# First attention's softmax denominators moved to the transposed-sum path, its last-head context buffers re-homed, and the final weight loads of the second attention re-spaced

A Trainium2 kernel in raw Bass for eight cores, reviewed for correctness before it was run.

## The reference

~~~python
import numpy as np
import jax
import jax.numpy as jnp
def _softmax(x, axis=-1):
    return jax.nn.softmax(x, axis=axis)
def _gelu(x):
    return jax.nn.gelu(x, approximate=True)
def _silu(x):
    return jax.nn.silu(x)
def _sigmoid(x):
    return jax.nn.sigmoid(x)
def _layernorm(x, axis=-1, eps=1e-5):
    m = jnp.mean(x, axis=axis, keepdims=True)
    v = jnp.var(x, axis=axis, keepdims=True)
    return (x - m) / jnp.sqrt(v + eps)
def _scatter_add(tgt, idx, src, axis=0):
    return tgt.at[idx].add(src)
def _segment_sum(src, seg, n):
    return jax.ops.segment_sum(src, seg, n)
kernel_name = 'mk_seq_postln_d1_jaxref_2048_37e4fd'
def setup_inputs(seed: int = 0):
    np.random.seed(seed)
    _w = jnp.asarray
    def _L0_attn_setup():
        import jax, jax.numpy as jnp
        import numpy as np
        D_MODEL = 2048
        HEADS = 16
        HEAD_DIM = D_MODEL // HEADS
        key = jax.random.key(seed)
        k1, k2, k3 = jax.random.split(key, 3)
        B, S = (1, 2048)
        x = jax.random.normal(k1, (B, S, D_MODEL), dtype=jnp.float32)
        Wqkv_w = jax.random.normal(k2, (D_MODEL + 2 * HEAD_DIM, D_MODEL), dtype=jnp.float32) * D_MODEL ** (-0.5)
        Wqkv_b = jnp.zeros((D_MODEL + 2 * HEAD_DIM,), dtype=jnp.float32)
        out_w = jax.random.normal(k3, (D_MODEL, D_MODEL), dtype=jnp.float32) * D_MODEL ** (-0.5)
        out_b = jnp.zeros((D_MODEL,), dtype=jnp.float32)
        return {'x': x, 'Wqkv_w': Wqkv_w, 'Wqkv_b': Wqkv_b, 'out_w': out_w, 'out_b': out_b}
    _L0_attn_in = _L0_attn_setup()
    def _L0_ffn_setup():
        import jax, jax.numpy as jnp
        import numpy as np
        N_HEAD = 16
        N_EMBD = 2048
        R = 8
        HEAD_DIM = N_EMBD // N_HEAD
        D_STD = HEAD_DIM - R
        THRESHOLD = 0.1
        B, T = (4, 1024)
        key = jax.random.key(seed)
        k1, k2, k3, k4, k5 = jax.random.split(key, 5)
        fused_dim = 2 * N_HEAD * D_STD + N_EMBD + 2 * N_HEAD * R
        x = jax.random.normal(k1, (B, T, N_EMBD), dtype=jnp.float32)
        Wa = jax.random.normal(k2, (N_EMBD, fused_dim), dtype=jnp.float32) * 0.02
        Wp = jax.random.normal(k3, (N_EMBD, N_EMBD), dtype=jnp.float32) * 0.02
        w_std = jax.random.uniform(k4, (N_HEAD,), dtype=jnp.float32, minval=0.3, maxval=0.7)
        w_rec = jax.random.uniform(k5, (N_HEAD,), dtype=jnp.float32)
        return {'x': x, 'Wa': Wa, 'Wp': Wp, 'w_std': w_std, 'w_rec': w_rec}
    _L0_ffn_in = _L0_ffn_setup()
    _d = {
        "L0_attn_x": _L0_attn_in["x"],
        "L0_attn_Wqkv_w": _L0_attn_in["Wqkv_w"],
        "L0_attn_Wqkv_b": _L0_attn_in["Wqkv_b"],
        "L0_attn_out_w": _L0_attn_in["out_w"],
        "L0_attn_out_b": _L0_attn_in["out_b"],
        "L0_ffn_Wa": _L0_ffn_in["Wa"],
        "L0_ffn_Wp": _L0_ffn_in["Wp"],
        "L0_ffn_w_std": _L0_ffn_in["w_std"],
        "L0_ffn_w_rec": _L0_ffn_in["w_rec"],
    }
    _x0 = _d["L0_attn_x"]
    _d["L0_attn_x"] = jax.random.normal(jax.random.fold_in(jax.random.key(seed), 1), (8, 2048, 2048), dtype=_x0.dtype)
    del _x0
    return _d
def reference(L0_attn_x, L0_attn_Wqkv_w, L0_attn_Wqkv_b, L0_attn_out_w, L0_attn_out_b, L0_ffn_Wa, L0_ffn_Wp, L0_ffn_w_std, L0_ffn_w_rec):
    def _L0_attn_ref(x, Wqkv_w, Wqkv_b, out_w, out_b):
        import jax, jax.numpy as jnp
        import numpy as np
        D_MODEL = 2048
        HEADS = 16
        HEAD_DIM = D_MODEL // HEADS
        B, S, _ = x.shape
        qkv = jnp.einsum('bsd,ed->bse', x, Wqkv_w) + Wqkv_b
        q = qkv[..., :D_MODEL]
        k = qkv[..., D_MODEL:D_MODEL + HEAD_DIM]
        v = qkv[..., D_MODEL + HEAD_DIM:]
        q = q.reshape(B, S, HEADS, HEAD_DIM)
        scale = 1.0 / np.sqrt(HEAD_DIM)
        scores = jnp.einsum('bqhd,bkd->bhqk', q, k) * scale
        min_val = jnp.finfo(scores.dtype).min
        causal = jnp.tril(jnp.ones((S, S), dtype=bool))
        scores = jnp.where(causal[None, None], scores, min_val)
        attn = jax.nn.softmax(scores, axis=-1)
        ctx = jnp.einsum('bhqk,bkd->bqhd', attn, v)
        ctx = ctx.reshape(B, S, D_MODEL)
        out = jnp.einsum('bsd,ed->bse', ctx, out_w) + out_b
        return out
    def _L0_ffn_ref(x, Wa, Wp, w_std, w_rec):
        import jax, jax.numpy as jnp
        import numpy as np
        N_HEAD = 16
        N_EMBD = 2048
        R = 8
        HEAD_DIM = N_EMBD // N_HEAD
        D_STD = HEAD_DIM - R
        THRESHOLD = 0.1
        B, T = (4, 1024)
        Bx, Tx, C = x.shape
        H, D, Ds, r = (N_HEAD, HEAD_DIM, D_STD, R)
        s_std = jnp.sqrt(jnp.clip(w_std, 1e-08, None))
        s_rec = jnp.sqrt(jnp.clip(w_rec, 1e-08, None))
        col_scale = jnp.concatenate([jnp.repeat(s_std, Ds), jnp.repeat(s_std, Ds), jnp.ones((C,), dtype=x.dtype), jnp.repeat(s_rec, r), jnp.repeat(s_rec, r)])
        Wb = Wa * col_scale[None, :]
        fused = x @ Wb
        q_std_end = H * Ds
        k_std_end = q_std_end + H * Ds
        v_end = k_std_end + C
        q_low_end = v_end + H * r
        def heads(t, d):
            return t.reshape(Bx, Tx, H, d).transpose(0, 2, 1, 3)
        Q_std = heads(fused[..., :q_std_end], Ds)
        K_std = heads(fused[..., q_std_end:k_std_end], Ds)
        V = heads(fused[..., k_std_end:v_end], D)
        Q_low = heads(fused[..., v_end:q_low_end], r)
        K_low = heads(fused[..., q_low_end:], r)
        use_ra = (w_rec > THRESHOLD)[None, :, None, None]
        q_tail = jnp.where(use_ra, K_low, Q_low)
        k_tail = jnp.where(use_ra, Q_low, K_low)
        Qf = jnp.concatenate([Q_std, q_tail], axis=-1)
        Kf = jnp.concatenate([K_std, k_tail], axis=-1)
        scale = 1.0 / jnp.sqrt(jnp.asarray(D, dtype=x.dtype))
        scores = jnp.einsum('bhtd,bhsd->bhts', Qf, Kf) * scale
        causal = jnp.tril(jnp.ones((Tx, Tx), dtype=bool))
        scores = jnp.where(causal[None, None], scores, jnp.finfo(scores.dtype).min)
        attn = jax.nn.softmax(scores, axis=-1)
        out = jnp.einsum('bhts,bhsd->bhtd', attn, V)
        y = out.transpose(0, 2, 1, 3).reshape(Bx, Tx, C)
        return y @ Wp
    x = L0_attn_x
    x = _layernorm(x + _L0_attn_ref(x, L0_attn_Wqkv_w, L0_attn_Wqkv_b, L0_attn_out_w, L0_attn_out_b), axis=-1)
    x = _layernorm(x + _L0_ffn_ref(x, L0_ffn_Wa, L0_ffn_Wp, L0_ffn_w_std, L0_ffn_w_rec), axis=-1)
    return x
~~~

## The kernel before

This version passed the check below.

Parts that the change does not touch are left out, as marked.

~~~python
import math
import contextlib
from collections import deque
import numpy as np
import concourse.bass as bass
import concourse.mybir as mybir
from concourse.bass_utils import run_bass_kernel_spmd
F32 = mybir.dt.float32
BF16 = mybir.dt.bfloat16
AF = mybir.ActivationFunctionType
ALU = mybir.AluOpType
AX = mybir.AxisListType
S = 2048
D = 2048
H = 16
NCH = D // 128
NJ = S // 128
NW = S // 512
ISQ = 1.0 / math.sqrt(128.0)
EPS = 1e-5
ENGINES = ("tensor", "vector", "scalar", "gpsimd", "sync")
CONST0 = 16928
# ... lines 23 to 27 left out
class Prog:
# ... lines 29 to 37 left out
    def do(self, eng, fn, waits=(), inc=None, inc_by=1):
# ... lines 39 to 52 left out
        return tokv
    def pe(self, fn, waits=(), inc=True):
        return self.do("tensor", fn, waits=waits, inc="mm" if inc else None)
    def ve(self, fn, waits=()):
        return self.do("vector", fn, waits=waits, inc="ve")
    def ac(self, fn, waits=()):
        return self.do("scalar", fn, waits=waits, inc="ac")
    def gp(self, fn, waits=()):
        return self.do("gpsimd", fn, waits=waits, inc="gp")
    def dma(self, eng, sem, out_ap, in_ap, waits=(), **kw):
        def fn(e, out_ap=out_ap, in_ap=in_ap, kw=kw):
            return e.dma_start(out_ap, in_ap, **kw)
        return self.do(eng, fn, waits=waits, inc=sem, inc_by=16)
    def emit(self):
        nc = self.nc
        with contextlib.ExitStack() as es:
            handles = {n: es.enter_context(nc.semaphore(n)) for n in self.counts}
            with nc.Block() as block:
                for eng_name in ENGINES:
# ... lines 72 to 74 left out
                    def body(eng, items=items):
                        waited = {}
                        for fn, waits, inc, inc_by in items:
                            for (sname, val) in waits:
                                if waited.get(sname, 0) < val:
                                    eng.wait_ge(handles[sname], val)
                                    waited[sname] = val
# ... lines 82 to 93 left out
STEPS = head_steps()
NST = len(STEPS)
WIN_END = [max(i for i, s in enumerate(STEPS) if s[0] == w) for w in range(NW)]
WIN_BEG = [min(i for i, s in enumerate(STEPS) if s[0] == w) for w in range(NW)]
# ... lines 98 to 103 left out
def build_program():
    nc = bass.Bass("TRN2", target_bir_lowering=False)
    x_d = nc.dram_tensor("x", [S, D], F32, kind="ExternalInput")
    xT_d = nc.dram_tensor("xT", [NW, 128, NCH, 512], F32, kind="ExternalInput")
    wq_d = nc.dram_tensor("wq", [18, 128, NCH * 128], F32, kind="ExternalInput")
    bqk_d = nc.dram_tensor("bqk", [128, 18], F32, kind="ExternalInput")
    wo_d = nc.dram_tensor("wo", [4, H, 128, 512], F32, kind="ExternalInput")
    bo_d = nc.dram_tensor("bo", [128, D], F32, kind="ExternalInput")
    wqk_d = nc.dram_tensor("wqk", [H, 2, 128, NCH * 128], F32, kind="ExternalInput")
    wv_d = nc.dram_tensor("wv", [H // 2, 128, NCH * 256], F32, kind="ExternalInput")
    wp_d = nc.dram_tensor("wp", [4, H, 128, 512], F32, kind="ExternalInput")
    csel_d = nc.dram_tensor("csel", [128, H], F32, kind="ExternalInput")
    wrec_d = nc.dram_tensor("wrecb", [128, H], F32, kind="ExternalInput")
    out_d = nc.dram_tensor("out", [S, D], F32, kind="ExternalOutput")
    x2_d = nc.dram_tensor("x2_res", [S, D], F32, kind="Internal")
    rr_d = nc.dram_tensor("rr_res", [2 * H, NW, 512], F32, kind="Internal")
    P = Prog(nc)
# ... lines 121 to 132 left out
    bqs = const("bqs", [128, H], F32)
    strip = const("strip", [128, 240], BF16)
    csel = const("csel_sb", [128, H], F32)
    wrecb = const("wrec_sb", [128, H], F32)
# ... lines 137 to 146 left out
    mbias = [const(f"mbias{i}", [128, 1], F32) for i in range(2)]
    lsum = [const(f"lsum{i}", [128, 1], F32) for i in range(2)]
    lsq = [const(f"lsq{i}", [128, 1], F32) for i in range(2)]
    lnm = [const(f"lnm{i}", [128, 1], F32) for i in range(2)]
    lms = [const(f"lms{i}", [128, 1], F32) for i in range(2)]
    lvar = [const(f"lvar{i}", [128, 1], F32) for i in range(2)]
    lrec = [const(f"lrec{i}", [128, 1], F32) for i in range(2)]
    linv = [const(f"linv{i}", [128, 1], F32) for i in range(2)]
    bufA = at("bufA", [128, H * S], BF16, A0)
    bufB = at("bufB", [128, H * S], BF16, B0)
    ws = [at(f"ws{i}", [128, NCH * 128], BF16, WS0 + 4096 * i) for i in range(3)]
    wk1 = at("wk1", [128, NCH * 128], BF16, WV0)
    wv1 = at("wv1", [128, NCH * 128], BF16, WV0 + 4096)
    wv2 = at("wv2", [128, NCH * 256], BF16, WV0)
    def row(name, off, cols, dt):
        return at(name, [128, cols], dt, X0 + off)
    kT = row("kT", 0, S, BF16)
    v1 = row("v1", 4096, S, BF16)
    q1 = [row(f"q1_{i}", 8192 + 4096 * i, S, BF16) for i in range(2)]
    pt1 = [row(f"pt1_{i}", 16384 + 2048 * i, 1024, BF16) for i in range(4)]
    acc1 = row("acc1", 32768, 1024, F32)
    hi1 = [row("hi1_0", 36864, 512, BF16), row("hi1_1", 24576, 512, BF16)]
    lo1 = [row("lo1_0", 37888, 512, BF16), row("lo1_1", 25600, 512, BF16)]
    f1 = [row(f"f1_{i}", 26624 + 2048 * i, 512, F32) for i in range(2)]
    cf1 = [row(f"cf1_{i}", 38912 + 2048 * i, 512, F32) for i in range(5)]
    cf1.append(row("cf1_5", 55296, 512, F32))
    rb1 = [row(f"rb1_{i}", 49152 + 2048 * i, 512, F32) for i in range(2)]
    rb1.append(row("rb1_2", 30720, 512, F32))
    r41 = row("r41", 53248, 512, F32)
    zs = [row(f"z{i}", 8192 * i, D, F32) for i in range(4)]
    x2bf = [row(f"x2bf{i}", 32768 + 4096 * i, D, BF16) for i in range(2)]
    sqs = row("sqs", 40960, 512, F32)
    bo = at("bo_sb", [128, D], F32, WV0)
    k2 = [row("k2_0", 0, S, BF16), row("k2_1", 20480, S, BF16)]
    q2 = [row("q2_0", 4096, S, BF16), row("q2_1", 24576, S, BF16)]
    v2 = [row(f"v2_{i}", 8192 + 4096 * i, S, BF16) for i in range(3)]
    pt2 = [row(f"pt2_{i}", 28672 + 2048 * i, 1024, BF16) for i in range(4)]
    acc2 = row("acc2", 36864, 1024, F32)
    tr2 = row("tr2", 40960, 512, F32)
    f2 = [row(f"f2_{i}", 38912 - 2048 * i, 512, F32) for i in range(2)]
    cf2 = [row(f"cf2_{i}", 43008 + 2048 * i, 512, F32) for i in range(5)]
    rb2 = [row("rb2", 53248, 512, F32)]
    r42 = row("r42", 55296, 512, F32)
    rl2 = [row(f"rl2_{i}", o, 512, F32) for i, o in enumerate((0, 2048, 12288, 14336))]
    root = contextlib.ExitStack()
    def ps(name, cols):
        return root.enter_context(nc.psum_tensor(name, [128, cols], F32))
    s_ps = [ps("s_ps0", 1024), ps("s_ps1", 1024)]
    pj = [ps("pj0", 512), ps("pj1", 512)]
    c_ps = ps("c_ps", 512)
    l_ps = ps("l_ps", 512)
    banks = [pj[0][:, :], pj[1][:, :], s_ps[0][:, 0:512], s_ps[0][:, 512:1024],
             s_ps[1][:, 0:512], s_ps[1][:, 512:1024], c_ps[:, :], l_ps[:, :]]
    bank_free = [None] * 8
    pj_free = [None, None]
    pj_turn = [0]
# ... lines 203 to 241 left out
    t0 = P.ve(lambda v: v.memset(strip[:, :], 0.0))
    tok_strip = P.ve(lambda v: v.memset(strip[:, 112:128], 1.0), waits=[t0])
    tok_bqs = P.ve(lambda v: v.tensor_scalar_mul(bqs[:, :], bqk[:, 0:H], ISQ), waits=tok_small)
    t0 = P.ve(lambda v: v.tensor_scalar_max(csel[:, :], csel[:, :], 1e-8), waits=[tok_cs])
    tok_m01 = P.ve(lambda v: v.tensor_single_scalar(m01[:, :], wrecb[:, :], 0.1, ALU.is_gt),
                   waits=[tok_wr])
    tok_ck = P.ac(lambda s: s.activation(colk[:, :], csel[:, :], AF.Sqrt), waits=[t0])
    tok_cq = P.ac(lambda s: s.mul(colq[:, :], colk[:, :], ISQ), waits=[tok_ck])
    spare = const("spare", [128, 1], F32)
    def load_exp():
        P.ac(lambda s: s.activation(spare[:, :], colk[:, 0:1], AF.Exp), waits=[tok_cq])
    load_exp()
    def gen_proj(lhs, rhs, waits_of, evac, free_after=None):
# ... lines 255 to 271 left out
    class Att:
        def __init__(self, tag, row0, kbuf, qbuf, vbuf, ctx, pt, acc, fold, fold_out, hi, lo,
                     cf, rb, rb_own, r4, split_at, l_at, r_at, bc_at, norm_at, turned=None,
                     cf_last=None):
# ... lines 276 to 339 left out
        def shift(self, h):
# ... lines 341 to 347 left out
            self.mb_ok[h] = P.ve(lambda v: v.reduce_max(mbias[e][:, :], pj[b][:, 0:128],
                                                        axis=AX.X, negate=True),
                                 waits=[tm, self.exp_tok.get((h - 1) * NST - 1)])
            pj_free[b] = self.mb_ok[h]
        def scores(self, g):
# ... lines 353 to 358 left out
            pcs = pieces(w, kind, chunk)
            def mm(t):
                last = None
                for (c, q0, o, n) in pcs:
                    last = t.matmul(sp[:, o:o + n], k[:, c * 128:(c + 1) * 128],
                                    q[:, w * 512 + q0:w * 512 + q0 + n], start=True, stop=True)
                return last
            self.s_tok[g] = P.pe(mm, waits=[self.q_ok[(h, w)], self.k_ok[(h, chunk // 4)],
                                            self.exp_tok.get(g - 2)] +
                                 ([bank_free[2 + 2 * (g % 2)], bank_free[3 + 2 * (g % 2)]]
# ... lines 369 to 372 left out
            b = g % 4
            pt = self.pt[b]
            self.exp_tok[g] = P.ac(lambda s: s.activation(pt[:, 0:n], sp[:, 0:n], AF.Exp,
                                                          bias=mbias[h % 2][:, :]),
                                   waits=[self.s_tok[g], self.mb_ok[h], self.pt_pe[b],
                                          self.pt_ve[b]] + (self.first_pt if g < 4 else []))
            ok = self.exp_tok[g]
            if kind != "full":
                step = pcs[1][2]
                blk = pt[:, 0:2 * step].rearrange("p (b n) -> p b n", b=2)[:, :, 0:128]
                ok = P.gp(lambda g_: g_.affine_select(
                    out=blk, in_=blk, pattern=[[0, 2], [1, 128]], compare_op=ALU.is_ge,
                    fill=0.0, base=0, channel_multiplier=-1), waits=[ok])
            self.p_ok[g] = ok
        def sources(self, w):
            if self.fold_out:
                return (self.fold[0][:, :], 0) if w == 0 else (self.fold[1][:, :], 1)
            return (self.acc[:, 512:1024], 0) if w == 0 else (self.acc[:, 0:512], 1)
        def sums(self, g):
            h, i = g // NST, g % NST
            if h == H - 1:
                return
            w, kind, chunk = STEPS[i]
            acc = self.acc
            pt = self.pt[g % 4]
            ok = self.p_ok[g]
            first = WIN_BEG[w]
            src, _ = self.sources(w)
            if w == 0:
                if kind == "a":
                    t1 = P.ve(lambda v: v.tensor_copy(src, pt[:, 0:512]),
                              waits=[ok, self.src_read[0]] +
                              ([] if self.fold_out else [self.fold_ok[NW - 1]]))
                    t = P.ve(lambda v: v.tensor_add(src[:, 128:512], src[:, 128:512],
                                                    pt[:, 512:896]), waits=[t1])
                    self.w0_ok = t
                else:
                    t1 = P.ve(lambda v: v.tensor_add(src[:, 256:512], src[:, 256:512],
                                                     pt[:, 0:256]), waits=[ok, self.w0_ok])
                    t = P.ve(lambda v: v.tensor_add(src[:, 384:512], src[:, 384:512],
                                                    pt[:, 256:384]), waits=[t1])
                    self.fold_ok[0] = t
                self.pt_ve[g % 4] = t
                return
            if i == first:
                self.first_tile = (pt, g % 4)
                return
            if i == first + 1:
                p0, b0 = self.first_tile
                t = P.ve(lambda v: v.tensor_add(acc[:, :], p0[:, :], pt[:, :]),
                         waits=[ok, self.p_ok[g - 1], self.fold_ok[w - 1] if w > 1 else
                                self.fold_ok[NW - 1]] +
                         ([] if self.fold_out else self.src_read))
                self.pt_ve[b0] = t
            elif kind == "full":
                t = P.ve(lambda v: v.tensor_add(acc[:, :], acc[:, :], pt[:, :]),
                         waits=[ok, self.acc_ok])
            elif kind == "a":
                P.ve(lambda v: v.tensor_add(acc[:, 0:512], acc[:, 0:512], pt[:, 0:512]),
                     waits=[ok, self.acc_ok])
                t = P.ve(lambda v: v.tensor_add(acc[:, 640:1024], acc[:, 640:1024],
                                                pt[:, 512:896]))
            else:
                P.ve(lambda v: v.tensor_add(acc[:, 256:512], acc[:, 256:512], pt[:, 0:256]),
                     waits=[ok, self.acc_ok])
                t = P.ve(lambda v: v.tensor_add(acc[:, 896:1024], acc[:, 896:1024],
                                                pt[:, 256:384]))
            self.acc_ok = t
            self.pt_ve[g % 4] = t
            if i == WIN_END[w]:
                self.fold_ok[w] = P.ve(lambda v: v.tensor_add(src, acc[:, 0:512],
                                                              acc[:, 512:1024]),
                                       waits=[t] + ([self.src_read[1]] if self.fold_out else []))
        def split_hi(self, w):
            src, _ = self.sources(w)
            hi = self.hi[w % len(self.hi)]
            self.hi_ok[w] = P.ac(lambda s: s.copy(hi[:, :], src),
                                 waits=[self.fold_ok[w], self.hl_free[w % len(self.hi)]])
        def split_lo(self, w):
            src, n = self.sources(w)
            hi, lo = self.hi[w % len(self.hi)], self.lo[w % len(self.hi)]
            self.lo_ok[w] = P.ve(lambda v: v.tensor_sub(lo[:, :], src, hi[:, :]),
                                 waits=[self.hi_ok[w], self.fold_ok[w],
                                        self.hl_free[w % len(self.hi)]])
            self.src_read[n] = self.lo_ok[w]
        def turn(self, w):
            src, n = self.sources(w)
            tr = self.turned
            t = P.ve(lambda v: v.transpose(tr[:, :], src), waits=[self.fold_ok[w], self.turn_ok])
            self.src_read[n] = t
            self.turn_ok = P.ve(lambda v: v.reduce_sum(
                l4[:, 16 * w:16 * w + 16], tr[:, :].rearrange("p (b k) -> p b k", k=32),
                axis=AX.X), waits=[t, self.l4_ok])
            if w == NW - 1:
                t = P.ve(lambda v: v.tensor_copy(l4hi[:, :], l4[:, :]),
                         waits=[self.turn_ok, self.hl_free[0]])
                self.l4_ok = P.ve(lambda v: v.tensor_sub(l4lo[:, :], l4[:, :], l4hi[:, :]),
                                  waits=[t])
        def lsum_turned(self, h):
            def mm(t):
                t.matmul(l_ps[0:64, 0:32], l4hi[:, :], quads[:, :], start=True, stop=False)
                return t.matmul(l_ps[0:64, 0:32], l4lo[:, :], quads[:, :], start=False, stop=True)
            self.l_tok[h] = P.pe(mm, waits=[self.l4_ok, tok_quads, self.r_tok.get(h - 1), bank_free[7]])
            self.hl_free[0] = self.l_tok[h]
        def lsum(self, h, w):
            hi, lo = self.hi[w % len(self.hi)], self.lo[w % len(self.hi)]
            def mm(t):
                last = None
                for half in (0, 1):
                    n = 2 * w + half
                    band = strip[:, 112 - 16 * n:240 - 16 * n]
                    for src in (hi, lo):
                        last = t.matmul(l_ps[:, 0:256], band, src[:, half * 256:half * 256 + 256],
                                        start=(n == 0 and src is hi),
                                        stop=(n == 2 * NW - 1 and src is lo))
                return last
            self.l_tok[h] = P.pe(mm, waits=[self.hi_ok[w], self.lo_ok[w], tok_strip] +
                                 ([self.r_tok.get(h - 1), bank_free[7]] if w == 0 else []))
            self.hl_free[w % len(self.hi)] = self.l_tok[h]
        def recip(self, h):
            if self.turned:
                self.r_tok[h] = P.ve(lambda v: v.reciprocal(self.r4[0:64, 0:32],
                                                            l_ps[0:64, 0:32]),
                                     waits=[self.l_tok[h], self.ro_tok.get(h - 1)])
                self.ro_tok[h] = P.dma(
                    "sync", f"{self.tag}ro",
                    rr_d[self.row0 + h, :, :].rearrange("w (b c) -> (w b) c", c=32),
                    self.r4[0:64, 0:32], waits=[self.r_tok[h]])
                return
            self.r_tok[h] = P.ve(lambda v: v.reciprocal(self.r4[:, 0:256], l_ps[:, 0:256]),
                                 waits=[self.l_tok[h], self.ro_tok.get(h - 1)])
            self.ro_tok[h] = P.dma(
                "sync", f"{self.tag}ro",
                rr_d[self.row0 + h, :, :].rearrange("w (a c) -> (w a) c", a=2),
                self.r4[0:128:16, 0:256], waits=[self.r_tok[h]])
        def rbuf(self, h, w):
            if h == H - 1:
                return self.fold[w % 2], None
            if h == H - 2 and self.rb_own:
                return self.rb_own[w], None
            n = (h * NW + w) % len(self.rb)
            return self.rb[n], n
        def cbuf(self, h, w):
            if h == H - 1 and self.cf_last[w] is not None:
                return self.cf_last[w], None
            m = (h * NW + w) % len(self.cf)
            return self.cf[m], m
        def bcast(self, h, w):
            rb, n = self.rbuf(h, w)
            free = self.rb_own_free if n is None else [self.rb_free[n]]
            self.rb_ok[(h, w)] = P.dma("sync", f"{self.tag}bc{w}", rb[:, :],
                                       rr_d[self.row0 + h, w:w + 1, :].broadcast_to([128, 512]),
                                       waits=[self.ro_tok[h]] + free)
        def norm(self, h, w):
            rb, n = self.rbuf(h, w)
            cf, m = self.cbuf(h, w)
            t = P.ve(lambda v: v.tensor_mul(self.ctx[:, h * S + w * 512:h * S + (w + 1) * 512],
                                            cf[:, :], rb[:, :]),
                     waits=[self.rb_ok[(h, w)], self.cf_ok[(h, w)]] + self.ctx_guard)
            if n is not None:
                self.rb_free[n] = t
            if m is not None:
                self.cf_free[m] = t
            self.norm_tok[(h, w)] = t
        def last_sums(self, g):
            h, i = g // NST, g % NST
            w, kind, chunk = STEPS[i]
            pt = self.pt[g % 4]
            pcs = pieces(w, kind, chunk)
            beg, end = i == WIN_BEG[w], i == WIN_END[w]
            b = (w + 1) % 2
            ones = strip[:, 112:113].broadcast_to([128, 128])
            def mm(t):
                last = None
                for n_, (c, q0, o, n) in enumerate(pcs):
                    last = t.matmul(pj[b][:, q0:q0 + n], ones, pt[:, o:o + n],
                                    start=(beg and n_ == 0), stop=(end and n_ == 1))
                return last
            t = P.pe(mm, waits=[self.p_ok[g], tok_strip] + ([pj_free[b]] if beg else []))
            if end:
                rb = self.fold[w % 2]
                self.rb_ok[(h, w)] = P.ve(
                    lambda v: v.reciprocal(rb[:, :], pj[b][:, :]),
                    waits=[t, self.norm_tok[(h, w - 2)] if w > 1 else None] + self.src_read)
                pj_free[b] = self.rb_ok[(h, w)]
        def values(self, g):
            h, i = g // NST, g % NST
            w, kind, chunk = STEPS[i]
            pt = self.pt[g % 4]
            pcs = pieces(w, kind, chunk)
            beg, end = i == WIN_BEG[w], i == WIN_END[w]
            def mm(t):
                last = None
                for n_, (c, q0, o, n) in enumerate(pcs):
                    last = t.matmul(c_ps[:, q0:q0 + n], self.vbuf(h)[:, c * 128:(c + 1) * 128],
                                    pt[:, o:o + n], start=(beg and n_ == 0),
                                    stop=(end and n_ == 1))
                return last
            if h == H - 1:
                self.last_sums(g)
            t = P.pe(mm, waits=[self.p_ok[g], self.v_ok[(h, chunk)], self.v_ok[(h, chunk + 1)]] +
                     ([self.c_free, bank_free[6]] if beg else []))
            self.pt_pe[g % 4] = t
            self.pv_done[h] = t
            if end:
                cf, m = self.cbuf(h, w)
                free = [self.cf_free[m]] if m is not None else \
                    [self.turn_ok, self.norm_tok[(H - 3, NW - 1)]]
                self.c_free = P.ac(lambda s: s.copy(cf[:, :], c_ps[:, :]),
                                   waits=[t] + free)
                self.cf_ok[(h, w)] = self.c_free
                if h == H - 1:
                    self.norm(h, w)
        def plan(self):
            out = {}
            def put(g, what, h, w=None):
                out.setdefault(g, []).append((what, h, w))
            for h in range(H - 1):
                g0, g1 = h * NST, (h + 1) * NST
                for w in range(NW):
                    put(g0 + self.split_at[w], "split", h, w)
                    if self.turned is None or w == NW - 1:
                        put(g0 + self.l_at[w], "lsum", h, w)
                    put(g1 + self.norm_at[w], "norm", h, w)
                    own = self.rb_own and h == H - 2
                    put(g1 + (self.bc_at[0] if own else self.bc_at[w]), "bcast", h, w)
                put(g1 + self.r_at, "recip", h)
            return out
        def add_up(self, g, n, todo):
            for what, hh, w in todo:
                if what == "split" and not self.turned:
                    self.split_hi(w)
            if g + 1 < n:
                self.sums(g + 1)
            for what, hh, w in todo:
                if what == "split":
                    (self.turn if self.turned else self.split_lo)(w)
        def run(self, target):
            n = H * NST
            plan = self.plan()
            self.scores(0)
            self.sums(0)
            for g in range(n):
                h, i = g // NST, g % NST
                if g + 1 < n:
                    self.scores(g + 1)
                if g in self.at_step:
                    self.at_step[g](self.exp_tok[g])
                todo = plan.get(g, [])
                if not self.turned:
                    self.add_up(g, n, todo)
                for what, hh, w in todo:
                    if what == "recip":
                        self.recip(hh)
                for what, hh, w in todo:
                    if what == "norm":
                        self.norm(hh, w)
                for what, hh, w in todo:
                    if what == "bcast":
                        self.bcast(hh, w)
                self.feed(target(h, i))
                if self.turned:
                    self.add_up(g, n, todo)
                if g > 0:
                    self.values(g - 1)
                for what, hh, w in todo:
                    if what == "lsum" and not self.turned:
                        self.lsum(hh, w)
                    elif what == "lsum":
                        self.lsum_turned(hh)
            self.values(n - 1)
    at1 = Att("a1", 0, lambda h: kT, lambda h: q1[h % 2], lambda h: v1, bufA, pt1, acc1, f1,
              True, hi1, lo1, cf1, rb1, None, r41, (3, 7, 13, 21), (8, 10, 15, 23), 4,
              (6, 7, 8, 12), (10, 12, 14, 16))
    def xt(c, w):
        return bufB[:, (w * NCH + c) * 512:(w * NCH + c + 1) * 512]
    def load_ws(n, src, tok_free):
        ws_tok[n % 3] = P.dma("gpsimd", f"ws{n % 3}", ws[n % 3][:, :], src, waits=[tok_free])
    wo_tok, wp_tok = [], []
    xt_end, x2_end = [None], [None]
    def load_big(buf, src, ew, waits):
        return P.dma("gpsimd", f"big{ew}",
                     buf[:, ew * H * 512:(ew + 1) * H * 512].rearrange("p (h e) -> p h e", h=H),
                     src[ew, :, :, :].rearrange("h p e -> p h e"), waits=waits)
    def idle(n):
        for _ in range(n):
            yield 1.0
    def early_tile(att, ctx, wbuf, w_tok):
        for h in range(H):
            def mm(t, h=h):
                return t.matmul(l_ps[:, :], ctx[:, h * S:h * S + 128],
                                wbuf[:, h * 512:(h + 1) * 512], start=(h == 0),
                                stop=(h == H - 1))
            att.tile = P.pe(mm, waits=[w_tok[0], att.norm_tok[(h, 0)], att.r_tok[H - 2]],
                            inc=(h == H - 1))
            yield 1.0
    def q1_group(h, w):
        wt = ws[h % 3]
        lw = ws_tok[h % 3]
        def evac(b, tok):
            at1.q_ok[(h, w)] = P.ac(lambda s: s.activation(
                q1[h % 2][:, w * 512:(w + 1) * 512], b[:, :], AF.Identity,
                bias=bqs[:, h:h + 1], scale=ISQ),
                waits=[tok, tok_bqs, at1.s_done.get((h - 2, w))])
            return at1.q_ok[(h, w)]
        def after(tok):
            if w == 0 and h == H - 1:
                wo_tok.append(load_big(bufB, wo_d, 0, [tok]))
            if w == NW - 1 and h + 3 < H:
# ... lines 682 to 726 left out
    def turn_v(w):
        b = sets[w % 2][1]
        def mm(t):
            last = None
            for j in range(4):
                last = t.matmul(b[:, j * 128:(j + 1) * 128], vt[w][:, j * 128:(j + 1) * 128],
                                ident[:, :], start=True, stop=True)
            return last
        t = P.pe(mm, waits=[vt_ok[w], tok_ident])
        at1.first_pt = [t]
        t = P.ve(lambda v: v.tensor_copy(v1[:, w * 512:(w + 1) * 512], b), waits=[t])
# ... lines 738 to 782 left out
    ztok = [None] * 4
    tok_bo = P.dma("sync", "bo", bo[:, :], bo_d[:, :], waits=[kv_end[0], at1.v_ok[(0, NJ - 1)]])
    at1.at_step[(H - 2) * NST + 13] = lambda tok: wo_tok.append(
        load_big(bufB, wo_d, 1, [xt_end[0], tok]))
# ... lines 787 to 792 left out
    def outproj(att, ctx, wbuf, w_tok, resid, first_z, zfree, bias_tok, finish, hooks,
# ... lines 794 to 796 left out
        def next_bank():
            b = (7, 1, 2, 3, 4, 5, 6, 0)[turn[0] % 8]
            turn[0] += 1
            return b
        def heads(b, j, ew, hs, waits, inc):
            def mm(t):
                last = None
                for h in hs:
# ... lines 805 to 807 left out
                return last
            return P.pe(mm, waits=waits, inc=inc)
        def load_z(j, waits):
            ztok[j % 4] = P.dma("sync", f"zl{j % 4}", zs[j % 4][:, :],
# ... lines 812 to 814 left out
        def add_bias(j):
            if bias_tok is not None:
                z = zs[j % 4]
                ztok[j % 4] = P.gp(lambda g: g.tensor_add(z[:, :], z[:, :], bo[:, :]),
                                   waits=[ztok[j % 4], bias_tok])
        def evict(b, j, ew, tok):
            z, e = zs[j % 4], j % 4 % 2
            zc = z[:, ew * 512:(ew + 1) * 512]
# ... lines 823 to 835 left out
        def layernorm(j):
# ... lines 837 to 847 left out
            a = P.ve(lambda v: v.scalar_tensor_tensor(lvar[e][:, :], lsq[e][:, :], 1.0 / D,
                                                      lms[e][:, :], op0=ALU.mult,
                                                      op1=ALU.subtract), waits=[a, q])
            a = P.ve(lambda v: v.reciprocal(lrec[e][:, :], lvar[e][:, :]), waits=[a])
            a = P.ac(lambda s: s.activation(linv[e][:, :], lrec[e][:, :], AF.Sqrt), waits=[a])
            if j == NJ - 1 and finish_part is not None:
                for part in range(4):
# ... lines 855 to 907 left out
    def blend(h):
# ... lines 909 to 911 left out
        a = P.ve(lambda v: v.tensor_sub(lt, kt, qt),
                 waits=[ws_tok[slot(h, 0)], ws_tok[slot(h, 1)], tok_m01, blend_ok.get(h - 1)])
        a = P.ve(lambda v: v.tensor_scalar_mul(lt, lt, m01[:, h:h + 1]), waits=[a])
        P.ve(lambda v: v.tensor_add(qt, qt, lt), waits=[a])
# ... lines 916 to 918 left out
    def finish1(j, z, tok):
# ... lines 920 to 924 left out
        st1["tp"][jb] = P.dma(
            "sync", f"tp{jb}",
            bufA[:, :].rearrange("p (c s) -> p c s", c=NCH)[:, :, j * 128:(j + 1) * 128],
            x2bf[jb][:, :].rearrange("p (c f) -> p c f", c=NCH),
            waits=[tok_bf], transpose=True)
        x2t_ok[j] = st1["tp"][jb]
        return [tok_store, tok_bf]
    zrel1, c1_end = outproj(at1, bufA, bufB, wo_tok, x_d, range(4),
                            [[at1.pv_done[H - 1]]] * 3 + [[at1.norm_tok[(H - 1, NW - 1)]]], tok_bo, finish1,
                            {8: lambda: blend(0)})
    tok_wv2 = [P.dma("gpsimd", "lwk", wv2[:, :], wv_d[0, :, :], waits=[P.tok("gp")])]
    at2 = Att("a2", H, lambda h: k2[h % 2], lambda h: q2[h % 2], lambda h: v2[h % 3], bufB, pt2,
              acc2, f2, False, [], [], cf2, rb2, rl2, r42, (0, 4, 10, 18), (0, 0, 0, 21), 2,
# ... lines 938 to 970 left out
    def v2_pair(g, t0):
        b = next_pj()
        tok = None
        for n in range(2 * NCH):
# ... lines 975 to 981 left out
            if n == 2 * NCH - 1:
                for i in range(2):
# ... lines 984 to 986 left out
                    te = P.ve(lambda v, src=src, dst=dst: v.tensor_copy(dst, src),
                              waits=[tok, at2.pv_done.get(h - 3)] + vguard[h % 3])
                    at2.v_ok[(h, t0)] = te
                    at2.v_ok[(h, t0 + 1)] = te
                pj_free[b] = te
                if t0 == NJ - 2 and g + 1 < H // 2:
                    tok_wv2[0] = P.dma("gpsimd", "lwk", wv2[:, :], wv_d[g + 1, :, :], waits=[tok])
            yield 0.5
    for w in range(3):
# ... lines 996 to 1003 left out
    at2.inserts.clear()
    for t, fn in ((10, at2.stats), (12, at2.shift)):
        vp = v2_pair(0, t)
        for _ in range(NCH):
# ... lines 1008 to 1012 left out
    def stream2():
        for h in range(1, H):
            for kind in ("q", "k"):
                for w in range(NW):
                    for u in qk2_group(h, w, kind):
                        yield u
            at2.insert(7.0, lambda h=h: at2.stats(h))
            at2.insert(22.0, lambda h=h: at2.shift(h))
            if h % 2 == 0:
                for t in range(0, NJ, 2):
                    for u in v2_pair(h // 2, t):
                        yield u
        for u in idle(66):
            yield u
        for u in early_tile(at2, bufB, bufA, wp_tok):
            yield u
    at2.stream = stream2()
    def begin2(h):
        return 384.0 * (h // 2) + (128.0 if h % 2 else 0.0)
    def lead2(h):
        return (30.0 if h == H - 1 else 36.0) if h % 2 else 0.0
    def target2(h, i):
        a = begin2(h) + lead2(h)
        b = begin2(h + 1) + lead2(h + 1) if h < H - 1 else a + 64.0
        return a + (b - a) * (i + 1) / NST
    at2.at_step[(H - 1) * NST + 7] = lambda tok: wp_tok.append(
        load_big(bufA, wp_d, 1, [x2_end[0], tok]))
    at2.at_step[(H - 1) * NST + 13] = lambda tok: wp_tok.extend(
        load_big(bufA, wp_d, i, [x2_end[0], tok]) for i in (2, 3))
    at2.run(target2)
    for i in (0, 1):
        bank_free[i] = pj_free[i]
        bank_free[2 + i] = at2.exp_tok[n1 - 2]
        bank_free[4 + i] = at2.exp_tok[n1 - 1]
    bank_free[6] = at2.c_free
    ztok[0] = ztok[1] = ztok[2] = ztok[3] = None
    stored = [None] * 4
    def finish2(j, z, tok):
        stored[j % 4] = P.dma("sync", f"st{j % 4}", out_d[j * 128:(j + 1) * 128, :], z[:, :],
                              waits=[tok])
        return [stored[j % 4]]
    def finish2_part(j, z, tok, part):
        o = part * (D // 4)
        stored.append(P.dma("sync" if part % 2 == 0 else "scalar", f"sl{part}",
                            out_d[j * 128:(j + 1) * 128, o:o + D // 4], z[:, o:o + D // 4],
                            waits=[tok]))
    outproj(at2, bufB, bufA, wp_tok, x2_d, range(4),
            [[at2.pv_done[H - 1], at2.norm_tok[(H - 2, NW - 1)]]] * 4, None, finish2, {}, finish2_part)
    P.do("sync", lambda e: None, waits=stored)
    P.do("gpsimd", lambda e: None, waits=stored)
    P.emit()
    root.close()
    return nc
_NC_CACHE = None
def kernel(L0_attn_x, L0_attn_Wqkv_w, L0_attn_Wqkv_b, L0_attn_out_w, L0_attn_out_b,
           L0_ffn_Wa, L0_ffn_Wp, L0_ffn_w_std, L0_ffn_w_rec):
    global _NC_CACHE
    if _NC_CACHE is None:
        _NC_CACHE = build_program()
# ... lines 1072 to 1120 left out
~~~

## The change

The first attention block stops splitting its row sums into bf16 high and low halves for sixteen banded matmuls per head. It uses the path the second attention already has: a 32x32 vector transpose, a short reduction and one small two-pass matmul per head. The first copy of each head's window-0 sum moves from the Vector engine to the Scalar engine, and the last head's late context copies take over the idle accumulator. The last three `Wp` slabs are requested at evenly spaced steps, so the output projection finds them ready.

~~~diff
--- before.py
+++ after.py
@@ -164,10 +164,9 @@
     v1 = row("v1", 4096, S, BF16)
     q1 = [row(f"q1_{i}", 8192 + 4096 * i, S, BF16) for i in range(2)]
     pt1 = [row(f"pt1_{i}", 16384 + 2048 * i, 1024, BF16) for i in range(4)]
     acc1 = row("acc1", 32768, 1024, F32)
-    hi1 = [row("hi1_0", 36864, 512, BF16), row("hi1_1", 24576, 512, BF16)]
-    lo1 = [row("lo1_0", 37888, 512, BF16), row("lo1_1", 25600, 512, BF16)]
+    tr1 = row("tr1", 36864, 512, F32)
     f1 = [row(f"f1_{i}", 26624 + 2048 * i, 512, F32) for i in range(2)]
     cf1 = [row(f"cf1_{i}", 38912 + 2048 * i, 512, F32) for i in range(5)]
     cf1.append(row("cf1_5", 55296, 512, F32))
     rb1 = [row(f"rb1_{i}", 49152 + 2048 * i, 512, F32) for i in range(2)]
@@ -399,11 +398,14 @@
             first = WIN_BEG[w]
             src, _ = self.sources(w)
             if w == 0:
                 if kind == "a":
-                    t1 = P.ve(lambda v: v.tensor_copy(src, pt[:, 0:512]),
-                              waits=[ok, self.src_read[0]] +
-                              ([] if self.fold_out else [self.fold_ok[NW - 1]]))
+                    if self.fold_out:
+                        t1 = P.ac(lambda s: s.copy(src, pt[:, 0:512]),
+                                  waits=[ok, self.src_read[0]])
+                    else:
+                        t1 = P.ve(lambda v: v.tensor_copy(src, pt[:, 0:512]),
+                                  waits=[ok, self.src_read[0], self.fold_ok[NW - 1]])
                     t = P.ve(lambda v: v.tensor_add(src[:, 128:512], src[:, 128:512],
                                                     pt[:, 512:896]), waits=[t1])
                     self.w0_ok = t
                 else:
@@ -442,20 +444,8 @@
             if i == WIN_END[w]:
                 self.fold_ok[w] = P.ve(lambda v: v.tensor_add(src, acc[:, 0:512],
                                                               acc[:, 512:1024]),
                                        waits=[t] + ([self.src_read[1]] if self.fold_out else []))
-        def split_hi(self, w):
-            src, _ = self.sources(w)
-            hi = self.hi[w % len(self.hi)]
-            self.hi_ok[w] = P.ac(lambda s: s.copy(hi[:, :], src),
-                                 waits=[self.fold_ok[w], self.hl_free[w % len(self.hi)]])
-        def split_lo(self, w):
-            src, n = self.sources(w)
-            hi, lo = self.hi[w % len(self.hi)], self.lo[w % len(self.hi)]
-            self.lo_ok[w] = P.ve(lambda v: v.tensor_sub(lo[:, :], src, hi[:, :]),
-                                 waits=[self.hi_ok[w], self.fold_ok[w],
-                                        self.hl_free[w % len(self.hi)]])
-            self.src_read[n] = self.lo_ok[w]
         def turn(self, w):
             src, n = self.sources(w)
             tr = self.turned
             t = P.ve(lambda v: v.transpose(tr[:, :], src), waits=[self.fold_ok[w], self.turn_ok])
@@ -473,23 +463,8 @@
                 t.matmul(l_ps[0:64, 0:32], l4hi[:, :], quads[:, :], start=True, stop=False)
                 return t.matmul(l_ps[0:64, 0:32], l4lo[:, :], quads[:, :], start=False, stop=True)
             self.l_tok[h] = P.pe(mm, waits=[self.l4_ok, tok_quads, self.r_tok.get(h - 1), bank_free[7]])
             self.hl_free[0] = self.l_tok[h]
-        def lsum(self, h, w):
-            hi, lo = self.hi[w % len(self.hi)], self.lo[w % len(self.hi)]
-            def mm(t):
-                last = None
-                for half in (0, 1):
-                    n = 2 * w + half
-                    band = strip[:, 112 - 16 * n:240 - 16 * n]
-                    for src in (hi, lo):
-                        last = t.matmul(l_ps[:, 0:256], band, src[:, half * 256:half * 256 + 256],
-                                        start=(n == 0 and src is hi),
-                                        stop=(n == 2 * NW - 1 and src is lo))
-                return last
-            self.l_tok[h] = P.pe(mm, waits=[self.hi_ok[w], self.lo_ok[w], tok_strip] +
-                                 ([self.r_tok.get(h - 1), bank_free[7]] if w == 0 else []))
-            self.hl_free[w % len(self.hi)] = self.l_tok[h]
         def recip(self, h):
             if self.turned:
                 self.r_tok[h] = P.ve(lambda v: v.reciprocal(self.r4[0:64, 0:32],
                                                             l_ps[0:64, 0:32]),
@@ -498,14 +473,8 @@
                     "sync", f"{self.tag}ro",
                     rr_d[self.row0 + h, :, :].rearrange("w (b c) -> (w b) c", c=32),
                     self.r4[0:64, 0:32], waits=[self.r_tok[h]])
                 return
-            self.r_tok[h] = P.ve(lambda v: v.reciprocal(self.r4[:, 0:256], l_ps[:, 0:256]),
-                                 waits=[self.l_tok[h], self.ro_tok.get(h - 1)])
-            self.ro_tok[h] = P.dma(
-                "sync", f"{self.tag}ro",
-                rr_d[self.row0 + h, :, :].rearrange("w (a c) -> (w a) c", a=2),
-                self.r4[0:128:16, 0:256], waits=[self.r_tok[h]])
         def rbuf(self, h, w):
             if h == H - 1:
                 return self.fold[w % 2], None
             if h == H - 2 and self.rb_own:
@@ -576,9 +545,9 @@
             self.pv_done[h] = t
             if end:
                 cf, m = self.cbuf(h, w)
                 free = [self.cf_free[m]] if m is not None else \
-                    [self.turn_ok, self.norm_tok[(H - 3, NW - 1)]]
+                    [self.turn_ok, self.fold_ok[NW - 1], self.norm_tok[(H - 3, NW - 1)]]
                 self.c_free = P.ac(lambda s: s.copy(cf[:, :], c_ps[:, :]),
                                    waits=[t] + free)
                 self.cf_ok[(h, w)] = self.c_free
                 if h == H - 1:
@@ -598,16 +567,13 @@
                     put(g1 + (self.bc_at[0] if own else self.bc_at[w]), "bcast", h, w)
                 put(g1 + self.r_at, "recip", h)
             return out
         def add_up(self, g, n, todo):
-            for what, hh, w in todo:
-                if what == "split" and not self.turned:
-                    self.split_hi(w)
             if g + 1 < n:
                 self.sums(g + 1)
             for what, hh, w in todo:
                 if what == "split":
-                    (self.turn if self.turned else self.split_lo)(w)
+                    self.turn(w)
         def run(self, target):
             n = H * NST
             plan = self.plan()
             self.scores(0)
@@ -618,9 +584,9 @@
                     self.scores(g + 1)
                 if g in self.at_step:
                     self.at_step[g](self.exp_tok[g])
                 todo = plan.get(g, [])
-                if not self.turned:
+                if self.fold_out:
                     self.add_up(g, n, todo)
                 for what, hh, w in todo:
                     if what == "recip":
                         self.recip(hh)
@@ -630,21 +596,20 @@
                 for what, hh, w in todo:
                     if what == "bcast":
                         self.bcast(hh, w)
                 self.feed(target(h, i))
-                if self.turned:
+                if not self.fold_out:
                     self.add_up(g, n, todo)
                 if g > 0:
                     self.values(g - 1)
                 for what, hh, w in todo:
-                    if what == "lsum" and not self.turned:
-                        self.lsum(hh, w)
-                    elif what == "lsum":
+                    if what == "lsum":
                         self.lsum_turned(hh)
             self.values(n - 1)
     at1 = Att("a1", 0, lambda h: kT, lambda h: q1[h % 2], lambda h: v1, bufA, pt1, acc1, f1,
-              True, hi1, lo1, cf1, rb1, None, r41, (3, 7, 13, 21), (8, 10, 15, 23), 4,
-              (6, 7, 8, 12), (10, 12, 14, 16))
+              True, [], [], cf1, rb1, None, r41, (3, 7, 13, 21), (0, 0, 0, 23), 4,
+              (6, 7, 8, 12), (10, 12, 14, 16), tr1,
+              [None, None] + [row(f"cl1_{i}", 32768 + 2048 * i, 512, F32) for i in range(2)])
     def xt(c, w):
         return bufB[:, (w * NCH + c) * 512:(w * NCH + c + 1) * 512]
     def load_ws(n, src, tok_free):
         ws_tok[n % 3] = P.dma("gpsimd", f"ws{n % 3}", ws[n % 3][:, :], src, waits=[tok_free])
@@ -1034,12 +999,11 @@
     def target2(h, i):
         a = begin2(h) + lead2(h)
         b = begin2(h + 1) + lead2(h + 1) if h < H - 1 else a + 64.0
         return a + (b - a) * (i + 1) / NST
-    at2.at_step[(H - 1) * NST + 7] = lambda tok: wp_tok.append(
-        load_big(bufA, wp_d, 1, [x2_end[0], tok]))
-    at2.at_step[(H - 1) * NST + 13] = lambda tok: wp_tok.extend(
-        load_big(bufA, wp_d, i, [x2_end[0], tok]) for i in (2, 3))
+    for n, ew in ((4, 1), (8, 2), (12, 3)):
+        at2.at_step[(H - 1) * NST + n] = lambda tok, ew=ew: wp_tok.append(
+            load_big(bufA, wp_d, ew, [x2_end[0], tok]))
     at2.run(target2)
     for i in (0, 1):
         bank_free[i] = pj_free[i]
         bank_free[2 + i] = at2.exp_tok[n1 - 2]
~~~

## The check

The check is the build for the chip, then a run in the instruction-level simulator with its race detector on. The run must end, and the outputs must be finite and agree with the reference within bounds. The ways it can end:

A. it passes
B. a data race: two accesses to the same memory (SBUF, PSUM or DRAM) that nothing orders, a PSUM bank conflict among them
C. a semaphore race: a wait that different increments can meet, or an increment or clear that is not ordered with a wait and can change what the wait sees
D. deadlock or hang: instructions wait on each other for ever, whether the build finds the cycle, the simulator stops, or the run times out
E. NaN or inf turns up in an output or on the way
F. wrong values: finite, but they differ from the reference by more than the check allows
G. a read of memory that was never written or still holds another tile's data, or an access out of bounds
H. the build refuses the kernel: no space, an operand or instruction that the hardware rules do not allow, or a check of the builder such as low-precision accumulation
I. the chip stops the program with an error

## The review, before the run

**Turn timing and the fold buffers (`at1`).** `WIN_END` is [1, 5, 11, 19] and NST is 20. `sums` runs one step ahead, so the folds are emitted at steps 0, 4, 10 and 18. The turns come at 3, 7, 13 and 21.
- `fold[1]` is rewritten at steps 4, 10 and 18. Each rewrite comes after the previous turn and waits on `self.src_read[1]`.
- Turn 3 of a head falls at step 1 of the next head, before that head's step-4 fold.
- `fold[0]` is rewritten at step 19, long after turn 0. Safe.

**Scalar-engine copy into `fold[0]`.** It waits on `[ok, self.src_read[0]]`, so the mask and the previous transpose are both done. The following Vector add waits on `t1`, and through it on the Pool mask. `pt_ve` is set to that add, so the exp four steps later is ordered after both readers of `pt`. Every token a wait names was emitted earlier in program order, so the new ACT wait on Pool cannot close a cycle.

**`tr1`, `l4`, `l4hi`, `l4lo`.**
- `tr1` occupies 36864..38912, the old `hi1_0`/`lo1_0` bytes, and overlaps no live row.
- Its reuse is ordered by `self.turn_ok`, and `l4` by `self.l4_ok`.
- `l4hi` and `l4lo` wait on `hl_free[0]`, the previous head's matmul. That matmul is at step 23, and the next write is at step 41 relative to the same head.
- These are now shared by two `Att` objects with separate tokens. `at1`'s last `recip` on Vector waits for the last matmul, so `at2`'s later Vector writes are ordered.

**`l_ps`.** `lsum_turned` is at step 23 and `recip` at step 24. The next group waits on `r_tok.get(h - 1)`, and `early_tile` waits on `r_tok[H - 2]`. The two matmuls form one start/stop group on `[0:64, 0:32]`, and only that region is read.

**Layout.** Row 16w+b, column c holds query 512w+32b+c. The store `"w (b c) -> (w b) c"` with c=32 matches what `bcast` reads per window. Precision matches `at2`: fp32 sums, then a bf16 high/low pair.

**`cl1_0`/`cl1_1` on top of `acc1` (32768..36864).** Head H-1 returns early from `sums`, so the last accumulator access is head H-2's final fold. The wait list gained `self.fold_ok[NW - 1]`, which covers it. The readers are `norm(H-1, 2)` and `norm(H-1, 3)` on Vector. The next writer is `x2bf0` in `finish1`, which follows a layernorm whose Vector steps come after those norms. Safe.

**Last head's reciprocals into `fold`.** `last_sums` waits on both `src_read` entries. Head H-2's turn 3 is emitted at step 1, before the step-6 write of `fold[1]`.

**`Wp` loads at steps 4, 8 and 12.** These overwrite bufA, which holds x2T, so `x2_end[0]` must be set before step 4 of the last head.
- The projection work in `stream2` totals 8·128 + 7·256 = 2816 units.
- `target2(14, 19)` is 2816 + 30 = 2846, so the last projection is emitted before head 15 starts.
- `ew=ew` binds each slab, and the order 1, 2, 3 is kept.
- The `big1`..`big3` semaphores are distinct, and their `Wo` use finished long before.

**Branch selection.** `run` now picks the `add_up` position by `fold_out`, which keeps both attentions where they were. The positional arguments line up with `turned` and `cf_last`. `hl_free[0]` already works with empty `hi`, because `at2` passes that.

**Least trust.** The weakest points lie in parts not shown. `tok_quads` must exist before `at1.run`. `wp_tok[0]` must be appended before step 4. No prologue buffer may sit in `f1` or `tr1` with a guard held only by the old engine. `first_pt` guards only the exp writes to the probability tiles, which suggests the staging lies there. None of these looks likely to fail.

Chances: A 88%, B 5%, C 1%, D 1%, E 1%, F 2%, G 1%, H 1%, I 0%.

Forecast: A.

## The result

The version passed the check. It also gave the right result on a Trainium2 chip.

## Which parts matter

Each of these was run through the same check:

- the change without its part at lines 446 to 491 (from `def split_hi(self, w):`) of the kernel before: passed the check
- the change without its part at lines 502 to 580 (from `self.r_tok[h] = P.ve(lambda v: v.reciprocal(self.r4[:, 0:256], l_ps[:,`) of the kernel before: passed the check

## Why

The version passes because each live part of the change keeps an ordering that can be traced, but for the parts left out, in the printed lines. Step numbers below use NST = 20 and `WIN_END` = [1, 5, 11, 19], taken from the shape of the steps since `head_steps` is left out.

**The fold buffers.** In `at1`, `sums` runs one step ahead, so window folds are emitted at steps 0, 4, 10 and 18, and turns at 3, 7, 13 and 21. Each rewrite of `fold[1]` in `sums` waits on `self.src_read[1]`, which, after the very first rewrite, the previous turn's transpose of that buffer has already set. Moving a turn past the next fold would make that wait name an older transpose. The transpose would then read the wrong window (not run).

**The copy on the Scalar engine.** `s.copy(src, pt[:, 0:512])` writes what Vector then adds to. The add carries `waits=[t1]`, and the copy carries `waits=[ok, self.src_read[0]]`. Without `t1`, Vector could add to bytes that the copy is still writing, and without `ok` the copy could read columns that Pool is still masking (not run). `src_read[0]` names the last transpose of the buffer; from the second head on, the exp before the copy already waits on a later Vector operation through `pt_ve`. `pt_ve` is the add, which follows the copy, so the exp that reuses the tile waits for both readers.

**The turned sums.** The transpose, `reduce_sum`, `l4hi` copy and `l4lo` subtraction form a chain in which each waits for the one before. `hl_free[0]` holds the `l4hi` and `l4lo` writes behind the last matmul. That matmul is emitted at step 23, and the next writes at step 41 of the same head's count. The layout agrees: row 16w + b, column c stands for query 512w + 32b + c, as `"w (b c) -> (w b) c"` stores it. The contents of `quads` are left out.

**`cl1_0` and `cl1_1` over `acc1`.** Head H-1 returns early from `sums`, so head H-2's last fold is the last access to `acc1`. By step 12 of head H-1, when the first copy into `cl1_0` is emitted, `self.turn_ok` is the reduction of head H-2's window 3. That reduction follows a transpose that waits on `fold_ok[3]`. `turn_ok` alone therefore orders the copy after the fold.

The run without lines 502 to 580 agrees. It drops the added `self.fold_ok[NW - 1]` and still passes, so that wait is redundant for this check. The rest of that part is the fallback of `recip`, which is never reached while `turned` is set.

**The `Wp` slabs.** They overwrite the second attention's input in `bufA`, so each load waits on `x2_end[0]`. The stream's projections total 8·128 + 7·256 = 2816 units, and `target2(14, 19)` is 2846, so they are emitted before head 15. Waiting there cannot block Pool's later masks in a cycle, because the projections come earlier. `ew=ew` matters: without it all three calls, made after the loop ended, would load slab 3 (not run).

**What the runs decide.** The run without lines 446 to 491 brings back `split_hi`, `split_lo` and `lsum`, which nothing calls, so its pass only confirms that they are dead. Neither run takes out the Scalar copy, `tr1`, the placement of the `cl1` rows, the position of `add_up` or the `Wp` loads. For those, what speaks is the passes with them in place, the chip result and the reading above. The place that sets `x2_end[0]` is left out.

## On a chip

The version also gave the right result on a Trainium2 chip, but one right result does not settle whether other timings on the chip could upset an order that nothing shown here exercises. The skill page on VectorE warns that back-to-back Vector operations with no semaphore can read stale data. In the code the new chain guards against this, since the transpose, the reduction, the copy and the subtraction each wait on the one before.

## The review in hindsight

The forecast was right. It was decided by working the schedule out in numbers: folds at 0, 4, 10 and 18 against turns at 3, 7, 13 and 21, and 2816 units against 2846 for the `Wp` loads. The step on the two `Att` objects also held: `at1`'s last `recip` waits for the matmul that reads `l4hi` and `l4lo`, and later Vector work follows it.

One step was right but stopped short. On the `cl1` rows the review wrote: "The wait list gained `self.fold_ok[NW - 1]`, which covers it." That token does cover the fold, but the run without that wait also passed. The printed `turn` shows why: its transpose waits on `self.fold_ok[w]`, and `turn_ok` is set from the reduction after it. The old list already ordered the copy behind the fold, and the review did not check whether `turn_ok` was enough.

## What to carry to other kernels

When a buffer is placed over a retired accumulator, name its last access and ask which token already in the wait list comes after it. Here `turn_ok` did, and a run without the added wait passed. When a step moves to another engine, check at least these: the moved step waits on the producer of its input and comes after the last readers of the buffer it writes, the consumer waits on the new token, and the next writer of the input waits on something later than every reader. Reverting code that nothing calls says nothing about the live part of a change.
